# A change to a kernel

A Trainium2 kernel in raw Bass. Each change is traced through the code before it is run; then its result is given, and at the end why.

## The inputs

From the reference program:

~~~python
kernel_name = 'mk_metaformer_d2_conv_nhwc512_r4_e36d92'
~~~

The reference program's inputs, by name, type and shape:

~~~text
x: float32 [8, 32, 64, 128]
L0_conv_w1r: float32 [32, 32, 32, 32]
L0_conv_w1i: float32 [32, 32, 32, 32]
L0_conv_w2r: float32 [32, 32, 32, 32]
L0_conv_w2i: float32 [32, 32, 32, 32]
L1_conv_lin_w: float32 [4, 128, 128]
L1_conv_lin_b: float32 [4, 128]
L1_conv_bn_g: float32 [4, 128]
L1_conv_bn_b: float32 [4, 128]
L1_conv_bn_m: float32 [4, 128]
L1_conv_bn_v: float32 [4, 128]
L1_ffn_Wg: float32 [128, 8]
L1_ffn_bg: float32 [8]
L1_ffn_W1: float32 [8, 128, 512]
L1_ffn_b1: float32 [8, 512]
L1_ffn_W2: float32 [8, 256, 128]
L1_ffn_b2: float32 [8, 128]
~~~

## The kernel

This version passes the check below. Parts that the changes do not touch are left out, as marked.

~~~python
from contextlib import ExitStack
import numpy as np
import concourse.bass as bass
from concourse import mybir
F32 = mybir.dt.float32
F32R = mybir.dt.float32r
BF16 = mybir.dt.bfloat16
I32 = mybir.dt.int32
U32 = mybir.dt.uint32
ALU = mybir.AluOpType
ACT = mybir.ActivationFunctionType
AXX = mybir.AxisListType.X
P = 128
B, H, W, C = 8, 32, 64, 128
HP = H // 2
G = 4
L, M = 64, 32
L2 = L // 2
O = 32
RB = 2 * B
# ... lines 21 to 28 stand in the diff
PAIRS = E * (E - 1) // 2
SLOT_TILES = 156
USED_TILES = NTILES + PAIRS - 1
SCALE, SHIFT, WA, WB, OFFA, OFFB, ROW = range(C, C + 7)
XW = C + 8
NG = NTILES // G
# ... lines 35 to 37 left out
NP2 = HP // 2
NT = 2 * B
TOKENS = B * H * W
def spectral_tables():
    nlat = W
    theta = np.pi * (np.arange(nlat) + 0.5) / nlat
    ct, st = np.cos(theta), np.sin(theta)
    p = np.zeros((L, C // 2 + 1, nlat), dtype=np.float64)
    p[0, 0] = 1.0 / np.sqrt(2.0)
    for m in range(L):
        if m > 0:
            p[m, m] = np.sqrt((2.0 * m + 1.0) / (2.0 * m)) * st * p[m - 1, m - 1]
        if m + 1 < L:
            p[m + 1, m] = np.sqrt(2.0 * m + 3.0) * ct * p[m, m]
        for l in range(m + 2, L):
            a = np.sqrt((4.0 * l * l - 1.0) / (l * l - m * m))
            b = np.sqrt((2.0 * l + 1.0) * (l - 1 - m) * (l - 1 + m) / ((2.0 * l - 3.0) * (l * l - m * m)))
            p[l, m] = a * ct * p[l - 1, m] - b * p[l - 2, m]
    weight = (st * np.pi / nlat).astype(np.float32)
    syn = p[:, :M].astype(np.float32)
    ana = syn * weight[None, None, :]
    ana_bd = np.zeros((P, M, P), np.float32)
    syn_bd = np.zeros((P, M, P), np.float32)
# ... lines 61 to 64 left out
    n = np.arange(C)[:, None] * np.arange(M)[None, :] * (2 * np.pi / C)
    fwd = np.concatenate([np.cos(n), -np.sin(n)], 1) * (np.sqrt(2 * np.pi) / C)
    fwd -= fwd.mean(0, keepdims=True)
    twice = np.where(np.arange(M) == 0, 1.0, 2.0)[None, :]
    inv = np.concatenate([np.cos(n) * twice, -np.sin(n) * twice], 1) / np.sqrt(2 * np.pi)
    inv[:, M] = 0.0
    inv_bd = np.zeros((P, 2 * C), np.float32)
    inv_bd[:64, :C] = inv_bd[64:, C:] = inv.T
    return {
        "identity": np.eye(P, dtype=np.float32),
# ... lines 75 to 81 stand in the diff
        "legendre_analysis": ana_bd.reshape(P, M * P),
        "legendre_synthesis": syn_bd.reshape(P, M * P),
        "fourier_forward": fwd.astype(np.float32),
        "fourier_inverse": inv_bd,
    }
def build(nc, t, out):
    with ExitStack() as ctx:
        def sb(name, shape, dt=F32, at=ctx):
            return at.enter_context(nc.sbuf_tensor(name, shape, dt))
        def pb(name, shape, dt=F32, at=ctx):
            return at.enter_context(nc.psum_tensor(name, shape, dt))
        def sem(name):
            return ctx.enter_context(nc.semaphore(name))
# ... lines 95 to 106 stand in the diff
            opcode_and_spikes(nc, t, sb, pb, sem, x_sb, ident, minus_half, weights, slots, routing)
        experts(nc, t, sb, pb, sem, x_sb, ident, slots, routing, out)
class Routing:
    def __init__(self, sb, sem):
        self.zero = sb("zero", [P, XW])
        self.s_zero = sem("e_zero")
# ... lines 113 to 118 left out
    def allocate(self, sb):
        self.pos = sb("r_pos", [P, NTILES], U32)
# ... lines 121 to 124 left out
        self.orders = kept[:, 0:8].rearrange("p a f -> p (a f)").rearrange("p (b h r m) -> p b h r m", b=B, h=HP, r=2)
        self.bias = sb("r_bias", [P, E * C])
    def scatter(self, nc, slots, x_sb, w, q):
        tile = (q // 2) * HP + w * 2 + q % 2
        at = self.pos[:, w * NT + q:w * NT + q + 1]
        nc.gpsimd.indirect_dma_start(slots, bass.IndirectOffsetOnAxis(at, 0), x_sb[:, tile, :], None).then_inc(self.s_sc, 16)
class Chain:
    def __init__(self, eng, s, base=0):
        self.eng, self.s, self.n, self.base = eng, s, 0, base
    def link(self, ins):
        self.n += 1
        ins.then_inc(self.s, 1)
        self.eng.wait_ge(self.s, self.base + self.n)
# ... lines 138 to 145 left out
def layer_norm_stats(nc, chain, st, tmp, src, n, eps, sign=1.0):
    for q in range(n):
        ins = nc.vector.bn_stats(st[:, q, :], src(q))
    chain.link(ins)
    return moments(nc, chain, st, tmp, eps, sign)
# ... lines 151 to 176 stand in the diff
            yT = sb("yT", [P, 2, G * P], at=a)
            f_sb = sb("f_sb", [P, M, HP, 2, B], at=a)
# ... lines 179 to 192 stand in the diff
            s_var = sem("a_variance")
            s_rstd = sem("a_inverse_deviation")
            s_tr = sem("a_transposed")
            s_yT = sem("a_channel_major")
            s_dft = sem("a_fourier")
            s_dftfree = sem("a_fourier_bank_free")
# ... lines 199 to 219 stand in the diff
                def _(dve):
                    def statistics(pair, k):
                        b = pair * 2 + k
                        dve.wait_ge(s_x[k], pair * 16 + 16)
                        layer_norm_stats(nc, Chain(dve, s_chain, b * LN_LINKS), st[:, k], tmp[:, k],
                                         lambda q: x_sb[:, bass.ds(b * HP + q, 1), 0:C], HP, 1e-6).then_inc(s_var, 1)
                    def scaled(pair, k):
                        b = pair * 2 + k
                        dve.wait_ge(s_rstd, b + 1)
                        for h in range(2):
                            q0 = h * 2 * G
                            dve.wait_ge(s_dft, b * G + 2 * h + 4)
                            nc.vector.tensor_tensor(
                                f_sb[:, :, q0:q0 + 2 * G, :, bass.ds(b, 1)].rearrange("p m q r b -> p q r (m b)"),
                                ps_f[:, 2 * k + h].rearrange("p q (r m) -> p q r m", r=2),
                                tmp[:, k, 3, q0:q0 + 2 * G].unsqueeze(2).unsqueeze(3).broadcast_to([P, 2 * G, 2, M]), ALU.mult)\
# ... lines 236 to 247 left out
                @block.gpsimd
                def _(pool):
                    nc.gpsimd.memset(minus_half[:, :], -0.5).then_inc(s_half, 1)
                    pool.wait_ge(s_half, 1)
                    with pool.Fori(0, B // 2) as pair:
# ... lines 253 to 264 stand in the diff
                    pe.wait_ge(s_idle, 1)
                    for n in range(WARMUP):
                        nc.tensor.matmul(ps_l[:, 0].rearrange("p m f -> p (m f)"), yT[:, 0, 0:P], yT[:, 1, :], start=True, stop=True)
                    pe.wait_ge(s_const, 32)
                    for pair in range(B // 2):
                        for k in range(2):
                            g0 = (pair * 2 + k) * G
                            def transposes(g):
                                pe.wait_ge(s_yT, g0 + g + 1)
                                for q in range(G):
                                    ins = nc.tensor.transpose(ps_t[:, g % 2, q * P:(q + 1) * P],
                                                              x_sb[:, (pair * 2 + k) * HP + g * G + q, 0:C], ident[:, :])
# ... lines 277 to 286 left out
                            pe.wait_ge(s_x[k], pair * 16 + 16)
                            for g in range(HP // G):
# ... lines 289 to 291 left out
                            fourier(HP // G - 1)
                    pe.wait_ge(s_pana, 16)
                    pe.wait_ge(s_dftfree, 2 * B + 4)
                    for m in range(M):
                        if m % 2 == 0 and m >= 4:
                            pe.wait_ge(s_c1, m // 2 - 1)
                        ins = nc.tensor.matmul(ps_l[:, (m // 2) % 2, m % 2, :], pana[:, m, :],
                                               f_sb[:, m].rearrange("p h r b -> p (h r b)"), start=True, stop=True)
# ... lines 300 to 302 left out
                def _(act):
                    act.sem_inc(s_yT, 2)
                    with act.Fori(0, B // 2) as pair:
                        for k in range(2):
                            bb = pair * 2 + k
                            for g in range(HP // G):
                                act.wait_ge(s_tr, bb * G + g + 1)
# ... lines 310 to 341 stand in the diff
            s_ea = sem("m_last_degrees_out")
            s_mw = [sem("mixed_stored_0"), sem("mixed_stored_1")]
            STORED = 16 * 2
            def need(eng, s, value):
                if value > 0:
                    eng.wait_ge(s, value)
# ... lines 348 to 377 stand in the diff
                        need(dve, s_mw[k], n // 2 * STORED)
                        for j in range(4):
                            rows = slice(32 * j, 32 * j + 32)
# ... lines 381 to 416 stand in the diff
                        need(act, s_mw[k], n // 2 * STORED)
                        for j in range(4):
                            rows = slice(32 * j, 32 * j + 32)
                            ins = nc.scalar.activation(mo[rows, k, :, M // 2:M, :],
# ... lines 421 to 453 stand in the diff
                        half_mixed(n, 0).then_inc(s_mh, 1)
                        pe.wait_ge(s_sd, 2 * n + 2)
                        pe.wait_ge(s_sa, 2 * n + 2)
                        need(pe, s_ea, n)
                        half_mixed(n, 1).then_inc(s_mm, 1)
    return mixed
def split3(nc, chain, parts, x, rest):
    chain.link(nc.vector.tensor_copy(parts[0], x))
    chain.link(nc.vector.tensor_tensor(rest, x, parts[0], ALU.subtract))
    chain.link(nc.vector.tensor_copy(parts[1], rest))
    return nc.vector.tensor_tensor(parts[2], rest, parts[1], ALU.subtract)
def synthesis_and_weights(nc, t, sb, pb, sem, ident, minus_half, keep, mixed, par_rows, s_par, routing):
    wqkv = sb("wqkv", [P, 3 * C], at=keep)
    wo = sb("wo", [P, 3, C], BF16, at=keep)
    bias = sb("bias", [P, 4 * C], BF16, at=keep)
    ones = sb("ones", [P, B, P], BF16, at=keep)
    einv = sb("einv", [P, 2 * C], at=keep)
    orders = routing.orders.rearrange("p b h r (m j) -> p m r (b h) j", j=4)
    with ExitStack() as a:
        psyn = sb("psyn", [P, M, P], at=a)
        gin = sb("gin", [P, 4, RB, M // 4, 16], at=a)
        ps_g = pb("ps_g", [P, 2, 2, 256], at=a)
        s_psyn = sem("c_legendre_loaded")
        s_einv = sem("c_fourier_loaded")
        s_gin = [sem(f"mixed_loaded_{j}") for j in range(4)]
        s_leg = sem("c_legendre")
        s_h = [sem("c_orders_even"), sem("c_orders_odd")]
        lw = sb("lw", [P, 4, C], at=a)
        par = sb("par", [P, 5, 4], at=a)
# ... lines 483 to 485 left out
        rest = sb("rest", [P, C], at=a)
        rest4 = sb("rest4", [P, 4], at=a)
        ps_w = pb("ps_w", [P, 4 * C], at=a)
        ps_b = pb("ps_b", [3, 4 * C], at=a)
        ps_p = pb("ps_p", [P, 5 * 4], at=a)
        s_load = sem("w_loaded")
        s_chain = sem("w_chain")
        s_var = sem("w_variance")
        s_rstd = sem("w_inverse_deviation")
        s_scaled = sem("w_scaled")
        s_t = sem("w_transposed")
        s_pt = sem("w_parameters_turned")
        def evacuate(copy, n2):
            j, at = n2 // 4, n2 % 4
            return copy(orders[:, 2 * at:2 * at + 2, :, :, j],
                        ps_g[:, n2 % 2].rearrange("p m (r bh) -> p m r bh", r=2))
        with nc.Block() as block:
            @block.sync
            def _(sp):
                sp.dma_start(lw[:, :, :], t["L1_conv_lin_w"].rearrange("i d c -> d i c")).then_inc(s_load, 16)
                sp.dma_start(psyn[:, :, :], t["legendre_synthesis"].rearrange("p (m q) -> p m q", m=M)).then_inc(s_psyn, 16)
                sp.dma_start(einv[:, :], t["fourier_inverse"]).then_inc(s_einv, 16)
                for j in range(4):
                    for op in range(2):
                        for half in range(2):
                            src = mixed[op].rearrange("l (j h r) f -> j h l (r f)", j=4, h=2)[j, half]
                            p0 = op * 64 + half * L2
                            sp.dma_start(gin[p0:p0 + L2, j].rearrange("p r m o -> p (r m o)"), src).then_inc(s_gin[j], 16)
            @block.gpsimd
            def _(pool):
                pool.wait_ge(s_var, 1)
                nc.gpsimd.tensor_tensor(col[:, 0, :], col[:, 0, :], minus_half[:, 0:4], ALU.pow).then_inc(s_rstd, 1)
            @block.vector
            def _(dve):
                chain = Chain(dve, s_chain)
                nc.vector.memset(bias[:, :], 0.0)
                nc.vector.memset(ones[:, :, :], 0.0)
# ... lines 523 to 542 left out
                split3(nc, chain, [wo[:, n, :] for n in range(3)], ps_w[:, 3 * C:4 * C], rest[:, :])
                for n2 in range(1, M // 2, 2):
                    dve.wait_ge(s_leg, n2 + 1)
                    evacuate(nc.vector.tensor_copy, n2).then_inc(s_h[1], 1)
            @block.scalar
            def _(act):
                for n2 in range(0, M // 2, 2):
                    act.wait_ge(s_leg, n2 + 1)
                    evacuate(lambda o, i: nc.scalar.activation(o, i, ACT.Copy), n2).then_inc(s_h[0], 1)
            @block.tensor
            def _(pe):
                pe.wait_ge(s_par, 80)
                nc.tensor.transpose(ps_p[:, :], par_rows[:, :], ident[0:20, 0:20]).then_inc(s_pt, 1)
                pe.wait_ge(s_scaled, 1)
                for i in range(4):
                    nc.tensor.transpose(ps_w[:, i * C:(i + 1) * C], lw[:, i, :], ident[:, :])
                for i in range(4):
                    ins = nc.tensor.transpose(ps_b[:, i * C:(i + 1) * C], bpart[:, i, :], ident[:, :])
                ins.then_inc(s_t, 1)
                pe.wait_ge(s_psyn, 16)
                for n in range(M):
                    j, at = n // (M // 4), n % (M // 4)
                    if at == 0:
                        pe.wait_ge(s_gin[j], 16 * 4)
                    if n % 2 == 0 and n >= 4:
                        pe.wait_ge(s_h[(n // 2) % 2], n // 4)
                    ins = nc.tensor.matmul(ps_g[:, (n // 2) % 2, n % 2, :], psyn[:, at * 4 + j, :],
                                           gin[:, j, :, at, :], start=True, stop=True)
# ... lines 571 to 573 left out
def opcode_and_spikes(nc, t, sb, pb, sem, x_sb, ident, minus_half, weights, slots, routing):
    wqkv, wo, bias, ones, einv, s_einv = weights
    h_sb = routing.orders
    xv = x_sb[:, :, 0:C].rearrange("p (b i j) c -> p b i j c", b=B, j=2)
    def payload(k, v):
        return x_sb[:, :, k].rearrange("p (b i j) -> p b i j", b=B, j=2)[:, :, v, :]
    def by_batch(row):
        return row.rearrange("p (b j) -> p b j", j=2)
    with ExitStack() as a:
# ... lines 583 to 592 left out
        ints = sb("ints", [P, 10, NT], I32, at=a)
# ... lines 594 to 606 left out
        so = sb("so", [P, 2, 2 * P], BF16, at=a)
        sy = sb("sy", [P, 2, 2, C], BF16, at=a)
        ps_q = pb("ps_q", [P, 2, 512], at=a)
        ps_kv = pb("ps_kv", [P, 2, G * C], at=a)
        ps_o = pb("ps_o", [P, 512], at=a)
        ps_y = pb("ps_y2", [P, 512], at=a)
        ps_t = pb("ps_turn", [P, 2, G * P], at=a)
# ... lines 614 to 618 left out
        before = sb("before", [P, P], BF16, at=a)
# ... lines 620 to 632 left out
        base = sb("base", [P, 1], at=a)
        filled = sb("filled", [P, PAIRS], at=a)
        fresh_i = sb("fresh_i", [P, PAIRS], I32, at=a)
# ... lines 636 to 638 left out
        back = sb("back", [P, PAIRS], at=a)
        end = sb("end", [P, 2, PAIRS], at=a)
# ... lines 641 to 703 left out
        s_x = sem("e_output_added")
# ... lines 705 to 710 left out
        def need(eng, s, value):
            if value > 0:
                eng.wait_ge(s, value)
        def grid_bank(u):
            return (ps_o if u % 2 == 0 else ps_y)[:, :]
        def orders_turned(pe, i, g):
            need(pe, s_chT, (i - 1) * 2 + g + 1)
            for q in range(G):
                ins = nc.tensor.transpose(ps_kv[:, g, q * P:(q + 1) * P],
                                          h_sb[:, g * G + q, 2 * i:2 * i + 2].rearrange("p h r m -> p (h r m)"), ident[:, :])
            ins.then_inc(s_ct, 1)
        def orders_copied(act, i, g):
            act.wait_ge(s_ct, i * 2 + g + 1)
            need(act, s_cg, ((i - 1) * 2 + g) * 2 + 2)
            nc.scalar.activation(hT[:, g, :], ps_kv[:, g, :], ACT.Copy).then_inc(s_chT, 1)
# ... lines 726 to 735 left out
        def grid_added(dve, i):
            for n in range(4):
                u = i * 4 + n
                dve.wait_ge(s_cg, u + 1)
                rows = xv[:, 2 * n:2 * n + 2, i]
                nc.vector.tensor_tensor(rows, rows, grid_bank(u).rearrange("p (b j c) -> p b j c", b=2, j=2), ALU.add).then_inc(s_ca, 1)
# ... lines 742 to 799 left out
        def route_stats(dve, v):
            dve.wait_ge(s_x, (v + 1) * B)
# ... lines 802 to 833 left out
        def route_start(dve, v):
# ... lines 835 to 845 left out
            chain.link(nc.vector.tensor_scalar(start[:, :], start[:, :], float(P), base[:, 0:1], ALU.mult, ALU.add))
            assert chain.n == START_LINKS, chain.n
        def route_place(dve, v):
            chain = Chain(dve, s_rspot, v * PLACE_LINKS + START_LINKS)
            wide = lambda x: x.unsqueeze(1).broadcast_to([P, NT, PAIRS])
            nc.vector.scalar_tensor_tensor(base[:, 0:1], upto[:, 1, 15 + PAIRS:], float(P), base[:, 0:1], ALU.mult, ALU.add)
# ... lines 852 to 876 left out
        def weights_upper(act):
            for k in range(4):
                act.wait_ge(s_folded, k + 1)
                nc.scalar.activation(routing.upper[:, k], routing.raw[:, k], ACT.Copy).then_inc(s_wh, 1)
# ... lines 881 to 888 left out
        def masked(dve, w, bp):
# ... lines 890 to 892 left out
            for ip in range(2):
                ins = nc.vector.scalar_tensor_tensor(kvm[:, bp % 2, ip], ps_kv[:, ip], float(4 ** bp), mask[:, :], ALU.mult, ALU.mult)
# ... lines 895 to 910 left out
        def project(pe, w, b):
# ... lines 912 to 918 left out
            for j in range(2):
                q, dst = 2 * b + j, ps_q[:, j]
                add_into(dst[:, 0:P], wqkv[:, 0:C], zT[:, q, :], b == 0)
                add_into(dst[:, 0:P], bias[:, 0:C], ones[:, b, :], False)
                add_into(dst[:, P:3 * P], zT[:, q, :], wqkv[:, C:3 * C], False)
                ins = add_into(dst[:, P:3 * P], ones[:, b, :], bias[:, C:3 * C], False)
            ins.then_inc(s_qkv, 1)
        def key_values(pe, w, bp):
            pe.wait_ge(s_spk, w * B + 2 * bp + 2)
            need(pe, s_kvm, w * 4 + bp)
            for n in range(4):
                b, j = 2 * bp + n // 2, n % 2
                for ip in range(2):
                    rows = slice(64 * ip, 64 * ip + 64)
                    ins = nc.tensor.matmul(ps_kv[:, ip, n * C:(n + 1) * C], spk[rows, b, j, C:2 * C],
                                           spk[rows, b, j, 2 * C:3 * C], start=True, stop=True)
            ins.then_inc(s_kv, 1)
        def attend(pe, w, b):
# ... lines 937 to 941 left out
            for j in range(2):
                for ip in range(2):
                    n = (b % 2) * 2 + j
                    ins = add_into(ps_o[:, j * P + ip * 64:j * P + ip * 64 + 64],
                                   kvm[:, (b // 2) % 2, ip, n * C:(n + 1) * C],
                                   spk[:, b, j, ip * 64:ip * 64 + 64], b + j + ip == 0)
            ins.then_inc(s_o, 1)
        def project_out(pe, w, b):
# ... lines 950 to 954 left out
            for j in range(2):
                dst = ps_y[:, j * C:(j + 1) * C]
                for n in range(3):
                    add_into(dst, so[:, b % 2, j * P:(j + 1) * P], wo[:, n, :], b + j + n == 0)
                ins = add_into(dst, ones[:, b, :], bias[:, 3 * C:4 * C], False)
            ins.then_inc(s_y, 1)
        def turn(pe, w, g):
# ... lines 962 to 965 left out
            for q in range(G):
                ins = nc.tensor.transpose(ps_t[:, 0, q * P:(q + 1) * P], z[:, g * G + q, :], ident[:, :])
            ins.then_inc(s_tr, 1)
        def route_turn(pe, v, g):
# ... lines 970 to 977 left out
            for q in range(G):
                ins = nc.tensor.transpose(ps_t[:, g % 2, q * P:(q + 1) * P], r_y[:, g * G + q, :], ident[:, :])
# ... lines 980 to 992 left out
        def scatter(pool, w, q0, q1):
# ... lines 994 to 998 left out
            for q in range(q0, q1):
                routing.scatter(nc, slots, x_sb, w, q)
        def add_output(pool, w, b):
            pool.wait_ge(s_sy, w * B + b + 1)
            rows = xv[:, b, w, :, :]
            nc.gpsimd.tensor_tensor(rows, rows, sy[:, b % 2], ALU.add).then_inc(s_x, 1)
# ... lines 1005 to 1011 left out
        def pay_power(pool, v):
            chain = Chain(pool, s_share, v * SHARE_LINKS)
            for k, n in ((OFFA, 0), (OFFB, 1)):
                nc.gpsimd.tensor_scalar(payload(k, v).bitcast(I32), by_batch(pair[:, n, :]), float(C), None, ALU.mult)
# ... lines 1016 to 1031 left out
        def deviation(pool, n):
            pool.wait_ge(s_var, n + 1)
            inverse_deviation(nc, tmp[:, 0], minus_half).then_inc(s_rstd, 1)
# ... lines 1035 to 1037 left out
        def deviation_2(pool, n):
            pool.wait_ge(s_var2, n + 1)
            inverse_deviation(nc, tmp[:, 1], minus_half).then_inc(s_rstd2, 1)
# ... lines 1041 to 1044 left out
        def route_deviation(pool, v):
            pool.wait_ge(s_rvar, v + 1)
            inverse_deviation(nc, r_tmp, minus_half).then_inc(s_rrstd, 1)
        def u_rows(act, n, q0, q1):
            if q0 == 0:
                act.wait_ge(s_rstd, n * 3 + 3)
            for q in range(q0, q1):
                ins = nc.scalar.activation(u[:, q, :], xv[:, q // 2, n, q % 2, 0:UC], ACT.Identity,
                                           bias=tmp[:, 0, 1, q:q + 1], scale=tmp[:, 0, 3, q:q + 1])
            if q1 == NT:
                ins.then_inc(s_u, 1)
        def x_rows(act, n, q0, q1):
            if q0 == 0:
                act.wait_ge(s_u, n + 1)
            for q in range(q0, q1):
                ins = nc.scalar.activation(tile(n)(q), tile(n)(q), ACT.Identity,
                                           bias=tmp[:, 0, 1, q:q + 1], scale=tmp[:, 0, 2, q:q + 1])
            if q1 == NT:
                ins.then_inc(s_xu, 1)
        def z_rows(act, n, g):
# ... lines 1065 to 1067 left out
            for q in range(g * G, (g + 1) * G):
                ins = nc.scalar.activation(z[:, q, :], tile(n)(q), ACT.Identity,
                                           bias=tmp[:, 1, 1, q:q + 1], scale=tmp[:, 1, 3, q:q + 1])
            ins.then_inc(s_z, 1)
        def major(act, n, g):
            act.wait_ge(s_tr, n * G + g + 1)
            need(act, s_qkv, (n - 1) * B + 2 * g + 2)
            nc.scalar.activation(zT[:, g * G:(g + 1) * G, :].rearrange("p q k -> p (q k)"), ps_t[:, 0, :], ACT.Copy).then_inc(s_zT, 1)
        def route_rows(act, v, g):
# ... lines 1077 to 1079 left out
            for q in range(g * G, (g + 1) * G):
                at = (q // 2) * HP + v * 2 + q % 2
                ins = nc.scalar.activation(r_y[:, q, :], tile(v)(q), ACT.Identity,
                                           bias=x_sb[:, at, SHIFT:SHIFT + 1], scale=x_sb[:, at, SCALE:SCALE + 1])
            ins.then_inc(s_ry, 1)
        def route_major(act, v, g):
            act.wait_ge(s_rt, v * G + g + 1)
            need(act, s_lg, v)
            nc.scalar.activation(rT[:, g * G:(g + 1) * G, :].rearrange("p q k -> p (q k)"), ps_t[:, g % 2, :], ACT.Copy).then_inc(s_rz, 1)
# ... lines 1089 to 1092 left out
        def sign_projected(act, w, b):
# ... lines 1094 to 1096 left out
            nc.scalar.activation(sig_q[:, b % 2], ps_q[:, :, 0:3 * C], ACT.Sign, bias=under_one[:, 0:1], scale=2.0 ** -b).then_inc(s_sq, 1)
        def sign_attended(act, w, b):
# ... lines 1099 to 1101 left out
            nc.scalar.activation(sig_o[:, b % 2], ps_o[:, 0:2 * P], ACT.Sign, bias=under_one[:, 0:1], scale=2.0 ** (1 - b)).then_inc(s_sgo, 1)
        def sign_output(act, w, b):
# ... lines 1104 to 1107 left out
            nc.scalar.activation(sig_y[:, b % 2], ps_y[:, 0:2 * C], ACT.Sign, bias=under_one[:, 0:1], scale=2.0 ** -b).then_inc(s_sgy, 1)
        def spike_output(act, w, b):
            k = w * B + b
            act.wait_ge(s_sgy, k + 1)
            need(act, s_x, k - 1)
            nc.scalar.activation(sy[:, b % 2].rearrange("p j c -> p (j c)"), sig_y[:, b % 2], ACT.Relu).then_inc(s_sy, 1)
        with nc.Block() as block:
            @block.sync
            def _(sp):
# ... lines 1117 to 1126 left out
                sp.wait_ge(routing.s_zero, 2)
                part = SLOT_TILES // 4
                for n in range(4):
                    sp.dma_start(slots.rearrange("(q p) c -> p q c", p=P)[:, n * part:(n + 1) * part, :],
                                 routing.zero[:, :].unsqueeze(1).broadcast_to([P, part, XW])).then_inc(routing.s_clear, 16)
# ... lines 1132 to 1146 left out
            def _(dve):
# ... lines 1148 to 1154 left out
                nc.vector.memset(base[:, :], 0.0)
# ... lines 1156 to 1378 left out
def experts(nc, t, sb, pb, sem, x_sb, ident, slots, routing, out):
# ... lines 1380 to 1384 left out
    with ExitStack() as a:
        upper_w, lower_w = routing.upper, routing.lower
        raw, bp = routing.raw, routing.bias
        table = sb("table", [1, SLOT_TILES, 2], I32, at=a)
        pay = sb("pay", [P, SLOTS, G, XW], at=a)
# ... lines 1390 to 1398 left out
        ps_h = pb("ps_h", [P, 2, 2, 2 * DFF], at=a)
        ps_a = pb("ps_a", [P, 2 * DFF], at=a)
        ps_u = pb("ps_u", [P, G * P], at=a)
        ps_y = pb("ps_y3", [P, 2, 512], at=a)
# ... lines 1403 to 1421 left out
        def need(eng, s, value):
            if not isinstance(value, int) or value > 0:
                eng.wait_ge(s, value)
        def one(at):
            return slice(at, at + 1) if isinstance(at, int) else bass.ds(at, 1)
        with nc.Block() as block:
            @block.sync
            def _(sp):
# ... lines 1430 to 1433 left out
                sp.wait_ge(routing.s_sc, NTILES * 16)
                sp.dma_start(table[:, :, :], slots.rearrange("(t p) c -> p t c", p=P)[0:1, :, OFFA:OFFB + 1].bitcast(I32))\
# ... lines 1436 to 1444 left out
            def _(pool):
                def prepare(i, m):
# ... lines 1447 to 1456 left out
                    nc.gpsimd.tensor_copy(index[:, m, :], pay[:, m, :, ROW].bitcast(U32)).then_inc(s_prep, 1)
                def scatter(i, m):
# ... lines 1459 to 1462 left out
                    nc.gpsimd.indirect_dma_start(out_rows, bass.IndirectOffsetOnAxis(at, 0), res[:, m % RES, :], None,
                                                 bounds_check=TOKENS - 1, oob_is_err=False).then_inc(s_out[m % RES], 16)
# ... lines 1465 to 1478 left out
            def _(dve):
                nc.vector.memset(u[:, :, :].rearrange("p m (q c) -> p (m q) c", c=P)[:, :, C - 1], 1.0).then_inc(s_ones, 1)
                def rest(i, m):
# ... lines 1482 to 1514 left out
                def turn(i, head=False, last=False):
                    for m in range(STEPS - SPARE if last else STEPS):
# ... lines 1517 to 1524 left out
                        if m % G == 2 and not (last and m > STEPS - G):
                            rest(i + (m + G) // STEPS, (m // G + 1) % SLOTS)
# ... lines 1527 to 1530 left out
                rest(0, 0)
# ... lines 1532 to 1540 left out
            def _(act):
                def upper(i, m):
# ... lines 1543 to 1545 left out
                    nc.scalar.activation(uTh[:, m], ps_u[:, :], ACT.Copy).then_inc(s_uh, 1)
# ... lines 1547 to 1550 left out
                def copied(n, k):
                    act.wait_ge(s_at, n + 1)
                    need(act, s_y, n - 1)
                    nc.scalar.activation(aT[:, k, :], ps_a[:, :], ACT.Copy).then_inc(s_ac, 1)
# ... lines 1555 to 1569 left out
            def _(pe):
                def transposes(i, m):
# ... lines 1572 to 1574 left out
                    for q in range(G):
                        ins = nc.tensor.transpose(ps_u[:, q * P:(q + 1) * P], u[:, m, q * P:(q + 1) * P], ident[:, :])
# ... lines 1577 to 1581 left out
                def hidden(i, m, at):
# ... lines 1583 to 1587 left out
                    for e in range(2):
                        dst, col = ps_h[:, k, e], bass.ds(at[e], C)
                        nc.tensor.matmul(dst, hi, upper_w[:, :, col], start=True, stop=False)
                        nc.tensor.matmul(dst, hi, lower_w[:, :, col], start=False, stop=False)
                        ins = nc.tensor.matmul(dst, lo, upper_w[:, :, col], start=False, stop=True)
                    ins.then_inc(s_h, 1)
                def turn_gated(n, k):
                    pe.wait_ge(s_act, n + 1)
                    need(pe, s_ac, n)
                    for h in range(4):
                        ins = nc.tensor.transpose(ps_a[:, h * P:(h + 1) * P], act_rows[:, k, h // 2, (h % 2) * P:(h % 2 + 1) * P],
                                                  ident[:, :])
                    ins.then_inc(s_at, 1)
                def expert_out(n, k, at):
                    pe.wait_ge(s_ac, n + 1)
                    need(pe, s_o, n - 1)
                    for e in range(2):
                        dst, col = ps_y[:, k, e * C:(e + 1) * C], bass.ds(at[e], C)
                        for h in range(2):
                            ins = nc.tensor.matmul(dst, aT[:, k, (2 * e + h) * P:(2 * e + h + 1) * P], raw[:, 4 + h, col],
# ... lines 1608 to 1635 left out
                n = USED_TILES
                at_out = [pe.snap(r, min_val=0, max_val=(E - 1) * C) for r in behind]
                turn_gated(n - 1, (n - 1) % 2)
                for m in (n - 2, n - 1):
                    q = m % G
# ... lines 1641 to 1652 stand in the diff
    out = nc.dram_tensor("out_dram", _OUT[0], F32, kind="ExternalOutput").ap()
    build(nc, tensors, out)
    r = run_bass_kernel_spmd(nc, [arrays], core_ids=[0])
    return r.results[0]["out_dram"]
~~~

## The check

Each version is built for the chip and then run in the instruction-level simulator with its race detector on. The run must end, and the outputs must be finite and agree with the reference within bounds. A version can fail by a data race, a semaphore race, a deadlock, NaN or inf, wrong values, a read of memory that it has not written, or a refusal by the build. The simulator fills memory that was never written with NaN and refuses most reads of bytes that still belong to an earlier tile.

## Change 1, to the kernel above

~~~diff
--- before.py
+++ after.py
@@ -21,8 +21,8 @@
 MQ = 8
 LQ = 4
 NCH = L2 // LQ
-LW = 8
-WS = 2
+WS = 4
+SB = 3
 WARMUP = 8
 NTILES = B * HP
 E, DFF = 8, 256
@@ -75,7 +75,6 @@
         "first_rank": np.tile(16.0 - np.arange(16), (P, NT)).astype(np.float32),
         "expert_number": np.tile(np.arange(E), (P, NT)).astype(np.float32),
         "pair_number": np.tile(np.arange(PAIRS), (P, 1)).astype(np.float32),
-        "token_row": (np.arange(NTILES)[None, :] * P + np.arange(P)[:, None]).astype(np.int32),
         "token_before": np.triu(np.ones((P, P)), 1).astype(np.float32),
         "nibble_key": np.tile(np.arange(16) - 16.0, (P, NT)).astype(np.float32),
         "head_mask": np.kron([1, 1, 2, 2], np.kron(np.eye(HEADS), np.full((C // HEADS,) * 2, ATTN_SCALE / 2))).astype(np.float32),
@@ -95,12 +94,11 @@
         x_sb = sb("x_sb", [P, B * HP, XW])
         ident = sb("ident", [P, P])
         minus_half = sb("minus_half", [P, 2 * HP])
-        x_view = t["x"].rearrange("b (hp ip) w c -> b (ip w) hp c", ip=2)
         slots = nc.dram_tensor("slots", [SLOT_TILES * P, XW], F32, kind="Internal").ap()
         routing = Routing(sb, sem)
         par_rows = sb("par_rows", [5 * 4, C])
         s_par = sem("norm_parameters_loaded")
-        mixed = spectral_conv(nc, t, sb, pb, sem, x_sb, ident, minus_half, x_view, routing, par_rows, s_par)
+        mixed = spectral_conv(nc, t, sb, pb, sem, x_sb, ident, minus_half, routing, par_rows, s_par)
         routing.allocate(sb)
         with ExitStack() as a:
             weights = synthesis_and_weights(nc, t, sb, pb, sem, ident, minus_half, a, mixed, par_rows, s_par, routing)
@@ -151,26 +149,14 @@
 LN_LINKS = 4
 def inverse_deviation(nc, tmp, minus_half):
     return nc.gpsimd.tensor_tensor(tmp[:, 3, :], tmp[:, 2, :], minus_half[:, 0:tmp.shape[2]], ALU.pow)
-def spectral_conv(nc, t, sb, pb, sem, x_sb, ident, minus_half, x_view, routing, par_rows, s_par):
-    spectral_w = [t["L0_conv_w1r"], t["L0_conv_w1i"], t["L0_conv_w2r"], t["L0_conv_w2i"]]
-    coef = nc.dram_tensor("coefficients", [M // MQ, H, L, MQ * RB], F32, kind="Internal").ap()
+def spectral_conv(nc, t, sb, pb, sem, x_sb, ident, minus_half, routing, par_rows, s_par):
+    coef = nc.dram_tensor("coefficients", [H, L, M // MQ, MQ * RB], F32, kind="Internal").ap()
     mixed = nc.dram_tensor("mixed", [2, L2, P, M // 4 * 16], F32, kind="Internal").ap()
     with ExitStack() as both:
-        wc = sb("wc", [P, WS, O, LW, M], at=both)
+        wc = sb("wc", [P, WS, O, LQ, M], at=both)
         s_w = [sem(f"mix_weights_{k}") for k in range(WS)]
-        s_wq = [sem(f"mix_weights_late_{k}") for k in range(WS * LW // LQ)]
-        w_late = [w.rearrange("i o (k l) m -> k i o (l m)", l=LQ) for w in spectral_w]
-        w_view = [w.rearrange("i o (k l) m -> k i o (l m)", l=LW) for w in spectral_w]
-        def load_w(eng, chunk):
-            slot = chunk % WS
-            for g in range(4):
-                eng.dma_start(wc[32 * g:32 * g + 32, slot].rearrange("i o l m -> i o (l m)"), w_view[g][chunk]).then_inc(s_w[slot], 16)
-        def load_late(eng, n):
-            k = n % (WS * LW // LQ)
-            at = n * LQ % LW
-            for g in range(4):
-                eng.dma_start(wc[32 * g:32 * g + 32, k * LQ // LW, :, at:at + LQ, :].rearrange("i o l m -> i o (l m)"), w_late[g][n])\
-                    .then_inc(s_wq[k], 16)
+        def load_w(eng, n):
+            eng.dma_start(wc[:, n % WS].rearrange("p o l m -> p (o l m)"), t["mixing_weights"][n]).then_inc(s_w[n % WS], 16)
         with ExitStack() as a:
             efwd = sb("efwd", [P, 2 * M], at=a)
             pana = sb("pana", [P, M, P], at=a)
@@ -179,14 +165,12 @@
             c1 = sb("c1", [P, 2, HP, MQ, RB], at=a)
             st = sb("st", [P, 2, HP, 6], at=a)
             tmp = sb("tmp", [P, 2, 4, HP], at=a)
-            token = sb("token", [P, NTILES], I32, at=a)
             ps_t = pb("ps_t", [P, 2, G * P], at=a)
             ps_f = pb("ps_f", [P, 4, 2 * G, 2 * M], at=a)
             ps_l = pb("ps_l", [P, 2, 2, 256], at=a)
             s_const = sem("a_constants")
             s_idle = sem("a_idle_operands_set")
             s_pana = sem("a_legendre_loaded")
-            s_token = sem("a_token_rows_loaded")
             s_x = [sem("x_loaded_0"), sem("x_loaded_1")]
             s_chain = sem("a_vector_chain")
             s_half = sem("a_exponent")
@@ -199,21 +183,29 @@
             s_leg = sem("a_legendre")
             s_c1 = sem("a_coefficients")
             s_cw = [sem("coefficients_stored_0"), sem("coefficients_stored_1")]
+            def quarter(q):
+                if q < 2:
+                    return c1[:, q]
+                done = f_sb[:, (q - 2) * MQ:(q - 1) * MQ].rearrange("p m q r b -> p (m q r b)")
+                return done.rearrange("p (ih m f) -> p ih m f", ih=HP, m=MQ)
             with nc.Block() as block:
                 @block.sync
                 def _(sp):
                     sp.dma_start(ident[:, :], t["identity"]).then_inc(s_const, 16)
                     sp.dma_start(efwd[:, :], t["fourier_forward"]).then_inc(s_const, 16)
-                    sp.dma_start(token[:, :], t["token_row"]).then_inc(s_token, 16)
                     for b in range(B):
                         if b >= 2:
                             sp.wait_ge(s_x[b % 2], 16 * (b // 2))
-                        sp.dma_start(x_sb[:, b * HP:(b + 1) * HP, 0:C], x_view[b]).then_inc(s_x[b % 2], 16)
+                        sp.dma_start(x_sb[:, b * HP:(b + 1) * HP, :], t["token_rows"][b]).then_inc(s_x[b % 2], 16)
                     sp.dma_start(pana[:, :, :], t["legendre_analysis"].rearrange("p (m q) -> p m q", m=M)).then_inc(s_pana, 16)
                     for n, name in enumerate(("lin_b", "bn_g", "bn_b", "bn_m", "bn_v")):
                         sp.dma_start(par_rows[4 * n:4 * n + 4, :], t[f"L1_conv_{name}"]).then_inc(s_par, 16)
                     for n in range(WS):
                         load_w(sp, n)
+                    for q in range(M // MQ):
+                        sp.wait_ge(s_c1, (q + 1) * MQ // 2)
+                        sp.dma_start(coef.rearrange("(ih ip) l q f -> (ip l) q ih f", ip=2)[:, q],
+                                     quarter(q).rearrange("p ih m f -> p ih (m f)")).then_inc(s_cw[q % 2], 16)
                     for k in range(2):
                         sp.wait_ge(s_cw[k], 32)
                 @block.vector
@@ -253,12 +245,9 @@
                         for k in range(2):
                             pool.wait_ge(s_var, pair * 2 + k + 1)
                             inverse_deviation(nc, tmp[:, k], minus_half).then_inc(s_rstd, 1)
-                    pool.wait_ge(s_token, 16)
                     nc.gpsimd.memset(routing.zero[:, :], 0.0).then_inc(routing.s_zero, 1)
                     pool.wait_ge(routing.s_zero, 1)
                     nc.gpsimd.memset(routing.zero[:, ROW:ROW + 1].bitcast(I32), TOKENS).then_inc(routing.s_zero, 1)
-                    nc.gpsimd.memset(x_sb[:, :, ROW + 1], 0.0)
-                    nc.gpsimd.tensor_copy(x_sb[:, :, ROW].bitcast(I32), token[:, :])
                 @block.tensor
                 def _(pe):
                     pe.sem_inc(s_dft, 2)
@@ -310,32 +299,21 @@
                                 act.wait_ge(s_dft, bb * G + g + 1)
                                 nc.scalar.activation(yT[:, g % 2, :], ps_t[:, g % 2, :], ACT.Copy)\
                                     .then_inc(s_yT, 1)
-                    def quarter(q):
-                        if q < 2:
-                            return c1[:, q]
-                        done = f_sb[:, (q - 2) * MQ:(q - 1) * MQ].rearrange("p m q r b -> p (m q r b)")
-                        return done.rearrange("p (ih m f) -> p ih m f", ih=HP, m=MQ)
                     for m2 in range(M // 2):
                         n = 2 * m2 // MQ
-                        k = n % 2
                         act.wait_ge(s_leg, m2 + 1)
                         ml = 2 * m2 % MQ
                         nc.scalar.activation(quarter(n)[:, :, ml:ml + 2, :].rearrange("p ih m f -> p m ih f"),
                                              ps_l[:, m2 % 2].rearrange("p m (ih f) -> p m ih f", ih=HP), ACT.Copy)\
                             .then_inc(s_c1, 1)
-                        if ml + 2 == MQ:
-                            act.wait_ge(s_c1, m2 + 1)
-                            act.dma_start(coef[2 * m2 // MQ].rearrange("(ih ip) l f -> (ip l) ih f", ip=2),
-                                          quarter(n).rearrange("p ih m f -> p ih (m f)")).then_inc(s_cw[k], 16)
         with ExitStack() as a:
-            coefc = sb("coefc", [P, 2, M // MQ, LQ, MQ, RB], at=a)
-            sblk = sb("sblk", [P, 2, LQ, M, 2 * RB], at=a)
+            sblk = sb("sblk", [P, SB, 2, LQ, M, RB], at=a)
             mo = sb("mo", [P, 2, 2, LQ * M // 4, 16], at=a)
             ps_m = pb("ps_m", [P, 2, M // 2, P], at=a)
-            s_cc = [sem("coefficients_loaded_0"), sem("coefficients_loaded_1")]
-            s_zero = sem("m_blocks_zeroed")
-            s_sd = sem("m_lower_blocks")
-            s_sa = sem("m_upper_blocks")
+            s_cc = [sem(f"coefficients_loaded_{k}") for k in range(SB)]
+            s_zero = [sem(f"m_blocks_zeroed_{k}") for k in range(SB)]
+            s_sd = sem("m_lower_blocks_rotated")
+            s_sa = sem("m_upper_blocks_rotated")
             s_mh = sem("m_first_degrees_mixed")
             s_mm = sem("m_mixed")
             s_ed = sem("m_first_degrees_out")
@@ -348,30 +326,40 @@
             with nc.Block() as block:
                 @block.sync
                 def _(sp):
-                    for n in range(WS * LW // LQ, NCH):
-                        sp.wait_ge(s_mm, n - WS * LW // LQ + 1)
-                        load_late(sp, n)
+                    def load_coef(n):
+                        for half in range(2):
+                            sp.dma_start(sblk[64 * half:64 * half + H, n % SB, half].rearrange("i l m f -> i (l m f)"),
+                                         coef[:, half * L2 + n * LQ:half * L2 + (n + 1) * LQ].rearrange("i l q f -> i (l q f)"))\
+                                .then_inc(s_cc[n % SB], 16)
+                    for n in range(SB):
+                        load_coef(n)
+                    for n in range(NCH):
+                        if n + SB < NCH:
+                            sp.wait_ge(s_mm, n + 1)
+                            load_coef(n + SB)
+                        if n + WS < NCH:
+                            load_w(sp, n + WS)
+                        sp.wait_ge(s_ed, n + 1)
+                        sp.wait_ge(s_ea, n + 1)
+                        for op in range(2):
+                            sp.dma_start(mixed[op, n * LQ:(n + 1) * LQ].rearrange("l p f -> p l f"),
+                                         mo[:, n % 2, op].rearrange("p (l m) o -> p l (m o)", l=LQ)).then_inc(s_mw[n % 2], 16)
                     for k in range(2):
                         sp.wait_ge(s_mw[k], STORED * NCH // 2)
                 @block.gpsimd
                 def _(pool):
-                    nc.gpsimd.memset(sblk[:, 1], 0.0).then_inc(s_zero, 1)
+                    for k in range(SB):
+                        nc.gpsimd.memset(sblk[64:128, k, 0], 0.0).then_inc(s_zero[k], 1)
                 @block.vector
                 def _(dve):
-                    nc.vector.memset(sblk[:, 0], 0.0).then_inc(s_zero, 1)
-                    dve.wait_ge(s_zero, 2)
-                    def blocks(n):
-                        k = n % 2
-                        dve.wait_ge(s_cc[k], n // 2 * 32 + 32)
-                        need(dve, s_mm, n - 1)
-                        for l in range(LQ):
-                            dst = sblk[0:64, k, l, :, 0:RB].rearrange("p (q m) f -> p q m f", q=M // MQ)
-                            src = coefc[0:32, k, :, l]
-                            nc.vector.tensor_copy(dst[0:32], src)
-                            nc.vector.tensor_scalar(dst[32:64, :, :, 0:B], src[:, :, :, B:RB], -1.0, None, ALU.mult)
-                            ins = nc.vector.tensor_copy(dst[32:64, :, :, B:RB], src[:, :, :, 0:B])
-                            if l % 2:
-                                ins.then_inc(s_sd, 1)
+                    for k in range(SB):
+                        nc.vector.memset(sblk[0:64, k, 1], 0.0).then_inc(s_zero[k], 1)
+                    def rotated(n):
+                        dve.wait_ge(s_cc[n % SB], n // SB * 32 + 32)
+                        for l in range(0, LQ, 2):
+                            src, dst = sblk[0:32, n % SB, 0, l:l + 2], sblk[32:64, n % SB, 0, l:l + 2]
+                            nc.vector.tensor_scalar(dst[:, :, :, 0:B], src[:, :, :, B:RB], -1.0, None, ALU.mult)
+                            nc.vector.tensor_copy(dst[:, :, :, B:RB], src[:, :, :, 0:B]).then_inc(s_sd, 1)
                     def evacuated(n):
                         k = n % 2
                         dve.wait_ge(s_mh, n + 1)
@@ -381,36 +369,19 @@
                             ins = nc.vector.tensor_copy(mo[rows, k, :, 0:M // 2, :],
                                                         ps_m[rows, 0].rearrange("p t (o op j) -> p op t o j", op=2, j=4)[:, :, :, :, j])
                         ins.then_inc(s_ed, 1)
-                    blocks(0)
+                    rotated(0)
                     for n in range(NCH):
                         if n + 1 < NCH:
-                            blocks(n + 1)
+                            rotated(n + 1)
                         evacuated(n)
                 @block.scalar
                 def _(act):
-                    def load_coef(n):
-                        need(act, s_sd, 2 * (n - 1))
-                        need(act, s_sa, 2 * (n - 1))
-                        for half in range(2):
-                            base = coef.rearrange("q i l f -> i q (l f)")
-                            off = (half * L2 + n * LQ) * MQ * RB
-                            act.dma_start(coefc[64 * half:64 * half + 32, n % 2].rearrange("i q l m f -> i q (l m f)"),
-                                         base[:, :, off:off + LQ * MQ * RB]).then_inc(s_cc[n % 2], 16)
-                    load_coef(0)
-                    load_coef(1)
-                    act.wait_ge(s_zero, 2)
-                    def blocks(n):
-                        k = n % 2
-                        act.wait_ge(s_cc[k], n // 2 * 32 + 32)
-                        need(act, s_mm, n - 1)
-                        for l in range(LQ):
-                            dst = sblk[64:128, k, l, :, RB:2 * RB].rearrange("p (q m) f -> p q m f", q=M // MQ)
-                            src = coefc[64:96, k, :, l]
-                            nc.scalar.activation(dst[0:32], src, ACT.Copy)
-                            nc.scalar.activation(dst[32:64, :, :, 0:B], src[:, :, :, B:RB], ACT.Copy, scale=-1.0)
-                            ins = nc.scalar.activation(dst[32:64, :, :, B:RB], src[:, :, :, 0:B], ACT.Copy)
-                            if l % 2:
-                                ins.then_inc(s_sa, 1)
+                    def rotated(n):
+                        act.wait_ge(s_cc[n % SB], n // SB * 32 + 32)
+                        for l in range(0, LQ, 2):
+                            src, dst = sblk[64:96, n % SB, 1, l:l + 2], sblk[96:128, n % SB, 1, l:l + 2]
+                            nc.scalar.activation(dst[:, :, :, 0:B], src[:, :, :, B:RB], ACT.Copy, scale=-1.0)
+                            nc.scalar.activation(dst[:, :, :, B:RB], src[:, :, :, 0:B], ACT.Copy).then_inc(s_sa, 1)
                     def evacuated(n):
                         k = n % 2
                         act.wait_ge(s_mm, n + 1)
@@ -421,33 +392,23 @@
                                                        ps_m[rows, 1].rearrange("p t (o op j) -> p op t o j", op=2, j=4)[:, :, :, :, j],
                                                        ACT.Copy)
                         ins.then_inc(s_ea, 1)
-                    blocks(0)
-                    load_coef(2)
+                    rotated(0)
                     for n in range(NCH):
                         if n + 1 < NCH:
-                            blocks(n + 1)
-                        if n + 3 < NCH:
-                            load_coef(n + 3)
+                            rotated(n + 1)
                         evacuated(n)
-                        act.wait_ge(s_ed, n + 1)
-                        act.wait_ge(s_ea, n + 1)
-                        for op in range(2):
-                            act.dma_start(mixed[op, n * LQ:(n + 1) * LQ].rearrange("l p f -> p l f"),
-                                         mo[:, n % 2, op].rearrange("p (l m) o -> p l (m o)", l=LQ)).then_inc(s_mw[n % 2], 16)
                 @block.tensor
                 def _(pe):
                     def half_mixed(n, half):
-                        c = n * LQ // LW
                         for t in range(M // 2):
                             l, m = half * 2 + t // (M // 4), t % (M // 4) * 4
-                            ins = nc.tensor.matmul(ps_m[:, half, t, :], sblk[:, n % 2, l, m:m + 4].rearrange("p m f -> p (m f)"),
-                                                   wc[:, c % WS, :, n * LQ % LW + l, m:m + 4], start=True, stop=True)
+                            ins = nc.tensor.matmul(ps_m[:, half, t, :], sblk[:, n % SB, :, l, m:m + 4].rearrange("p h m f -> p m h f"),
+                                                   wc[:, n % WS, :, l, m:m + 4], start=True, stop=True)
                         return ins
                     for n in range(NCH):
-                        if n < WS * LW // LQ:
-                            pe.wait_ge(s_w[n * LQ // LW], 64)
-                        else:
-                            pe.wait_ge(s_wq[n - WS * LW // LQ], 64)
+                        pe.wait_ge(s_w[n % WS], n // WS * 16 + 16)
+                        if n < SB:
+                            pe.wait_ge(s_zero[n], 2)
                         pe.wait_ge(s_sd, 2 * n + 1)
                         pe.wait_ge(s_sa, 2 * n + 1)
                         need(pe, s_ed, n)
@@ -1641,12 +1602,21 @@
                     expert_out(m, m % 2, at_out[2 * q:2 * q + 2])
 _CONSTANTS = spectral_tables()
 _OUT = ((B, H, W, C), "float32")
+def laid_out(inputs):
+    rest = {name: np.asarray(a) for name, a in inputs.items()}
+    x = rest.pop("x").reshape(B, HP, P, C).transpose(0, 2, 1, 3)
+    rows = np.zeros((B, P, HP, XW), np.float32)
+    rows[..., 0:C] = x
+    rows[..., ROW].view(np.int32)[...] = np.arange(TOKENS, dtype=np.int32).reshape(B, HP, P).transpose(0, 2, 1)
+    w = np.stack([rest.pop(f"L0_conv_{name}") for name in ("w1r", "w1i", "w2r", "w2i")])
+    w = w.reshape(4 * H, O, NCH, LQ, M).transpose(2, 0, 1, 3, 4).reshape(NCH, P, O * LQ * M)
+    return {"token_rows": rows, "mixing_weights": w, **rest}
 def kernel(**inputs):
     import concourse.bacc as bacc
     from concourse.bass_utils import run_bass_kernel_spmd
     nc = bacc.Bacc("TRN2", target_bir_lowering=False, num_devices=1)
     arrays, tensors = {}, {}
-    for name, a in {**inputs, **_CONSTANTS}.items():
+    for name, a in {**laid_out(inputs), **_CONSTANTS}.items():
         a = np.ascontiguousarray(a)
         arrays[f"in_{name}"] = a
         tensors[name] = nc.dram_tensor(f"in_{name}", a.shape, mybir.dt.from_np(a.dtype), kind="ExternalInput").ap()
~~~

### Trace

1. The diff in order.
   - Constants: `LW` goes, `WS = 4`, new `SB = 3`; `token_row` goes.
   - `x_view` goes; `coef` becomes `[H, L, M // MQ, MQ * RB]`.
   - `wc` becomes `[P, 4, O, LQ, M]` with one DMA per chunk; `s_wq` goes.
   - `token` and `s_token` go; `x_sb` is loaded whole.
   - `quarter` moves above the block, and the coefficient stores move to SP.
   - The Pool writes of `x_sb` ROW columns go.
   - `coefc` goes; `sblk` becomes `[P, 3, 2, 4, 32, 16]`, filled by DMA; `s_cc` grows to three and `s_zero` becomes per slot.
   - SP takes the coefficient loads, weight loads and mixed stores; beside DVE's zeroing, DVE and ACT only rotate and evacuate.
   - The matmul takes a strided stationary operand; PE waits on `s_w` and `s_zero`.
   - `laid_out` prepares `token_rows` and `mixing_weights`.

2. Host layout of x. The old view mapped partition `ip*64+w` and tile `b*16+hp`. The new `reshape(B, HP, P, C)` splits h into hp and ip and merges ip with w, then transposes to `[B, P, HP, C]`: the same element. ROW gets `arange(TOKENS)`, so entry (b, p, hp) is `(b*16+hp)*128+p`, the value of the removed table. The `.view(np.int32)` keeps the item size, so the strided view is legal and its assignment reaches `rows`. Columns 128..133 and 135 are zero, which covers the removed memset of `ROW + 1`. XW is 136 on both sides of the DMA.

3. Is any x access now unordered? In this block the printed readers use columns 0:C after `s_x[k]` reaches 16, 32, 48, 64. The Pool no longer touches `x_sb` here, and its two `s_zero` increments for `routing.zero` remain, so `sp.wait_ge(routing.s_zero, 2)` is still met. Closed.

4. Host layout of weights. The stack is (4, 32, 32, 32, 32); reshape gives (128, O, 8, 4, 32) and the transpose puts the chunk first. Row `32*g+i`, free (o, l, m) equals the old `wc[32*g:32*g+32]` content. One chunk is 4096 floats per partition, 16 KiB; four slots make 64 KiB, as 2*32*8*32*4 did.

5. Coefficient store. Row strides of `coef`: h 32768, l 512, q 128. For `(ip l)`, ip stride 32768 equals 64 times 512, so the group merges. After `[:, q]` the shape is [128, 16, 128]; `quarter(q)` gives [128, 16, 8*16]. SP waits `s_c1` at 4, 8, 12, 16; ACT adds 2 rows of m per increment, so quarter q is complete at 4(q+1). Quarter 2 lies in `f_sb[:, 0:8]`, overwritten from m2 = 8 after `s_leg` 9, when PE has finished m = 17. Quarter 3 covers m 8..15, also already consumed. Nothing rewrites a stored quarter in this phase. Both `s_cw` get 32 and SP waits for 32 before the block ends, so reuse of that SBUF and the loads from DRAM are ordered.

6. Space. `sblk` is 3*2*4*32*16*4 = 49152 bytes. The removed pair was 16384 + 32768 = 49152. Equal; `token` also disappears.

7. Coefficient load. Source `coef[:, half*32+n*4 : +4]` flattens to (l, q, m, r b) = 2048 floats; destination (l, m, f) is also 2048, with m = q*8+m'. DMA writes rows 0:32 of half 0 and 64:96 of half 1. DVE fills 32:64 half 0, ACT 96:128 half 1, Pool zeroes 64:128 half 0, DVE zeroes 0:64 half 1. These six regions cover every slot and are disjoint, so no unread NaN remains. Rotation writes only its own rows, so the zeros survive reuse of a slot.

8. Does PE read zeros before they exist? For n = 0, 1, 2 it waits `s_zero[n]` at 2, one increment from Pool and one from DVE. Later slots reuse the same regions, already ordered in PE's past.

9. Slot reuse with the removed `need(dve, s_mm, n - 1)`. For n = 3, DVE waits `s_cc[0]` at 64. SP issues that load only after `s_mm` reaches 1. PE reaches `s_mm` 1 only after both rotations of n = 0 (`s_sd` 2, `s_sa` 2) and both halves of its matmuls. Thus the DMA overwrite and the rotated write to slot 0 follow every old reader through s_mm and s_cc. n = 7: slot 1, count 7//3*32+32 = 96, loads 1, 4, 7. Correct. Both rotators have passed the earlier count before the next load starts, so two loads never share one counter unresolved.

10. Weight slots. Chunk 4 goes to slot 0 at SP trip n = 0, after `s_mm` 1, and PE waits `s_w[0]` at 4//4*16+16 = 32. Last is n = 3 loading chunk 7. The guard `n + SB < 8` holds for n ≤ 4, so every weight load has its wait ahead of it.

11. Could SP block itself? Trip 0 waits `s_mm` 1 (needs coefficients 0, weights 0), loads 3, then waits `s_ed` 1 and `s_ea` 1. Before evacuating 0, DVE and ACT rotate 1, already loaded. At trip 4 SP loads 7 after `s_mm` 5; evacuation of 4 needs rotation of 5, loaded at trip 2, and `s_mw[0]` at 64, given by stores 0 and 2. Trip 7 needs `s_mw[1]` 96, from stores 1, 3, 5. No cycle. The final wait is 128 on each.

12. Increment granularity. `rotated` signals after l 0..1 and after l 2..3. PE waits 2n+1 for half 0, which uses l = 0, 1, and 2n+2 for half 1, l = 2, 3. The unsignalled `tensor_scalar` precedes the signalled copy on the same engine, whose queue the Trainium skill ("PSUM — Partial Sum Buffer") calls strict FIFO. The pair writes disjoint columns and reads the DMA rows, so neither consumes the other.

13. Operand legality. Stationary operand `sblk[:, slot, :, l, m:m+4]` permuted to (m, h, f) has free dims 4, 2, 16 with steps 16, 2048, 1: 128 columns, three free dims, the last contiguous. Column order m, h, f equals the old m, 2*RB order. The Trainium skill ("SBUF — State Buffer") gives an operand as a start address with step/count pairs of a 4-D layout and 16-bit steps; 2048 fits. Rotations have partition plus three free dims, starts 0, 32, 64, 96, one input each. PSUM banks keep their `s_ed` and `s_ea` guards.

14. Weighing. No unordered access, stuck wait or changed element turned up. The riskiest new access is the DMA overwriting a `sblk` slot that PE and the rotators read; `sp.wait_ge(s_mm, n + 1)` before `load_coef(n + SB)` closes it. The residual doubt is the builder's handling of the three-free-dim stationary operand. The forecast is a pass.

Verdict before the run: it passes the check (chance of passing: 88 in 100).

### Result

The version was refused by the build.

~~~text
AssertionError: matmul: the stationary operand (lhsT) lowers to [[12288, 128], [16, 4], [2048, 2], [1, 16]], which must be a [K, M] pattern with exactly one free dimension (got 4 dims including the partition dim); slice or rearrange lhsT so its free dims merge (the compiler back end: "RHS AP can only have one free dimension")
  line 101, in build: mixed = spectral_conv(nc, t, sb, pb, sem, x_sb, ident, minus_half, routing, par_rows, s_par)
  line 400, in spectral_conv: @block.tensor
  line 415, in _: half_mixed(n, 0).then_inc(s_mh, 1)
  line 405, in half_mixed: ins = nc.tensor.matmul(ps_m[:, half, t, :], sblk[:, n % SB, :, l, m:m + 4].rearrange("p h m f -> p m h f"),
~~~

## Trying a fix

The message refuses the stationary operand of `half_mixed`: it lowers to partitions plus three free dims, `[16, 4]`, `[2048, 2]`, `[1, 16]`, and exactly one is allowed. Change 1 put the half outside `l` and `m` in `sblk` (`[P, SB, 2, LQ, M, RB]`), so the half steps `LQ * M * RB` = 2048 elements, while `m` steps 16. The order (m, h, f) cannot merge. The 12288 is the partition row, `3 * 2 * 4 * 32 * 16`. That order must stay, because evacuation takes `rows = slice(32 * j, 32 * j + 32)` for each m. A repair can store the halves beside each other inside every `m`: f steps 1, h 16, m 32, one run of 128. Permuting at the matmul cannot supply this; loads, zeroing and rotations must follow the new layout. The other printed stationary operands are plain slices or already grouped.

~~~diff
--- before.py
+++ after.py
@@ -308,5 +308,5 @@
                             .then_inc(s_c1, 1)
         with ExitStack() as a:
-            sblk = sb("sblk", [P, SB, 2, LQ, M, RB], at=a)
+            sblk = sb("sblk", [P, SB, LQ, M, 2, RB], at=a)
             mo = sb("mo", [P, 2, 2, LQ * M // 4, 16], at=a)
             ps_m = pb("ps_m", [P, 2, M // 2, P], at=a)
@@ -329,6 +329,6 @@
                     def load_coef(n):
                         for half in range(2):
-                            sp.dma_start(sblk[64 * half:64 * half + H, n % SB, half].rearrange("i l m f -> i (l m f)"),
-                                         coef[:, half * L2 + n * LQ:half * L2 + (n + 1) * LQ].rearrange("i l q f -> i (l q f)"))\
+                            sp.dma_start(sblk[64 * half:64 * half + H, n % SB, :, :, half, :].rearrange("i l m f -> i (l m) f"),
+                                         coef[:, half * L2 + n * LQ:half * L2 + (n + 1) * LQ].rearrange("i l q (m f) -> i (l q m) f", f=RB))\
                                 .then_inc(s_cc[n % SB], 16)
                     for n in range(SB):
@@ -350,13 +350,13 @@
                 def _(pool):
                     for k in range(SB):
-                        nc.gpsimd.memset(sblk[64:128, k, 0], 0.0).then_inc(s_zero[k], 1)
+                        nc.gpsimd.memset(sblk[64:128, k, :, :, 0, :], 0.0).then_inc(s_zero[k], 1)
                 @block.vector
                 def _(dve):
                     for k in range(SB):
-                        nc.vector.memset(sblk[0:64, k, 1], 0.0).then_inc(s_zero[k], 1)
+                        nc.vector.memset(sblk[0:64, k, :, :, 1, :], 0.0).then_inc(s_zero[k], 1)
                     def rotated(n):
                         dve.wait_ge(s_cc[n % SB], n // SB * 32 + 32)
                         for l in range(0, LQ, 2):
-                            src, dst = sblk[0:32, n % SB, 0, l:l + 2], sblk[32:64, n % SB, 0, l:l + 2]
+                            src, dst = sblk[0:32, n % SB, l:l + 2, :, 0, :], sblk[32:64, n % SB, l:l + 2, :, 0, :]
                             nc.vector.tensor_scalar(dst[:, :, :, 0:B], src[:, :, :, B:RB], -1.0, None, ALU.mult)
                             nc.vector.tensor_copy(dst[:, :, :, B:RB], src[:, :, :, 0:B]).then_inc(s_sd, 1)
@@ -380,5 +380,5 @@
                         act.wait_ge(s_cc[n % SB], n // SB * 32 + 32)
                         for l in range(0, LQ, 2):
-                            src, dst = sblk[64:96, n % SB, 1, l:l + 2], sblk[96:128, n % SB, 1, l:l + 2]
+                            src, dst = sblk[64:96, n % SB, l:l + 2, :, 1, :], sblk[96:128, n % SB, l:l + 2, :, 1, :]
                             nc.scalar.activation(dst[:, :, :, 0:B], src[:, :, :, B:RB], ACT.Copy, scale=-1.0)
                             nc.scalar.activation(dst[:, :, :, B:RB], src[:, :, :, 0:B], ACT.Copy).then_inc(s_sa, 1)
@@ -403,5 +403,5 @@
                         for t in range(M // 2):
                             l, m = half * 2 + t // (M // 4), t % (M // 4) * 4
-                            ins = nc.tensor.matmul(ps_m[:, half, t, :], sblk[:, n % SB, :, l, m:m + 4].rearrange("p h m f -> p m h f"),
+                            ins = nc.tensor.matmul(ps_m[:, half, t, :], sblk[:, n % SB, l, m:m + 4].rearrange("p m h f -> p (m h f)"),
                                                    wc[:, n % WS, :, l, m:m + 4], start=True, stop=True)
                         return ins
~~~

The stationary operand becomes one run of 128 elements in the old column order, and `sblk` keeps its 49152 bytes. Both sides of each load become [32, 128, 16], so a load has 4096 short runs, far below the descriptor limit. Zeroed and loaded bytes now interleave on the same partitions, yet stay disjoint, as the two engines' writes to `mo` already do. A second fault hidden behind the build refusal is the main doubt. Chance of passing: 87 in 100.

The patched version passed the check.

The run confirms that the grouped layout builds and that the interleaved loads, zeroing and rotations pass together; the patched version was not run on a chip. The patch cures the fault for the check. It gives up the loads' unbroken 2048-element destination row. The evacuations as written fix only that m is outermost; that h comes before f is fixed by the reader of `mixed`, `"l (j h r) f -> j h l (r f)"`. "The other printed stationary operands" leaves out `hi` and `lo`, whose definitions are not shown.

## Why change 1 failed

The deciding rule comes from the build's message: a matmul's stationary operand must be a partition dim and one free dim. A total of 128 columns does not satisfy it when the steps do not let the free dims merge into one.

The version before change 1 obeyed it. Its `sblk` ended in `M, 2 * RB`, so `m:m + 4` with all 32 values of the last dim was one contiguous run.

On a chip. The build refuses this version, so no program exists and nothing reaches a chip.

The trace in hindsight. Step 13 went wrong. It found the right pattern, "free dims 4, 2, 16 with steps 16, 2048, 1", and then accepted it from the SBUF page's general operand layout and the 16-bit step. That page describes what an operand encoding can hold, which does not settle what the build accepts as a matmul's stationary side. The step never asked whether that side has a narrower limit.

The diff printed a warning. The removed line flattened the stationary operand with `"p m f -> p (m f)"`, while the moving operand `wc[:, c % WS, :, n * LQ % LW + l, m:m + 4]` already had two free dims. The new line drops the flattening from the stationary operand alone. Step 14 named this operand as its residual doubt but ranked a closed slot reuse as the riskiest access.

The slot waits that steps 9 and 10 recount hold against the printed lines. The patched version keeps them and passed, so the check has now exercised that ordering.

To carry over. When a change re-lays the buffer behind a matmul's stationary operand, write out its step/count pairs and check that all free dims merge into one. A fitting column count and a fitting general operand layout do not establish that.
